# A change to a kernel

A Trainium2 kernel in raw Bass. Each change is traced through the code before it is run; then its result is given, and at the end why.

## The inputs

From the reference program:

~~~python
kernel_name = 'mk_prb_d1_jaxref_r8_34a4c9'
_drawn_inputs = setup_inputs
def setup_inputs(seed: int=0):
    np.random.seed(seed)
    _w = jnp.asarray
    def _L0_attn_setup():
        import jax, jax.numpy as jnp
        import numpy as np
        NUM_HEADS = 16
        HEAD_SIZE = 128
        def _alibi_mask(seq_len: int, num_heads: int) -> jnp.ndarray:
            if num_heads <= 8:
                slopes = jnp.asarray([1.0 / 2.0 ** i for i in range(num_heads)], dtype=jnp.float32)
            else:
                slopes = jnp.asarray([1.0 / 2.0 ** (i / 2.0) for i in range(num_heads)], dtype=jnp.float32)
            i = jnp.arange(seq_len)[:, None]
            j = jnp.arange(seq_len)[None, :]
            base = jnp.where(j <= i, -(i - j).astype(jnp.float32), -jnp.inf)
            return slopes[:, None, None] * base
        key = jax.random.key(seed)
        ks = jax.random.split(key, 5)
        H = 256
        s = 0.02
        return {'x': jax.random.normal(ks[0], (2, 256, H), dtype=jnp.float32), 'qkv_w': jax.random.normal(ks[1], (H, 3 * NUM_HEADS * HEAD_SIZE), dtype=jnp.float32) * s, 'qkv_b': jax.random.normal(ks[2], (3 * NUM_HEADS * HEAD_SIZE,), dtype=jnp.float32) * s, 'out_w': jax.random.normal(ks[3], (NUM_HEADS * HEAD_SIZE, H), dtype=jnp.float32) * s, 'out_b': jax.random.normal(ks[4], (H,), dtype=jnp.float32) * s}
    _L0_attn_in = _L0_attn_setup()
    def _L0_ffn_setup():
        import jax, jax.numpy as jnp
        import numpy as np
        HIDDEN = 256
        INTER = 688
        LUT_SIZE = 16
        def _ghost_linear(x, idx, lut):
            w = lut[idx]
            return jnp.einsum('bsh,oh->bso', x, w)
        key = jax.random.key(seed)
        k_x, k_lut, k_g, k_u, k_d = jax.random.split(key, 5)
        x = jax.random.normal(k_x, (2, 512, HIDDEN), dtype=jnp.float32)
        lut = jax.random.normal(k_lut, (LUT_SIZE,), dtype=jnp.float32) * 0.02
        gate_idx = jax.random.randint(k_g, (INTER, HIDDEN), 0, LUT_SIZE, dtype=jnp.int32)
        up_idx = jax.random.randint(k_u, (INTER, HIDDEN), 0, LUT_SIZE, dtype=jnp.int32)
        down_idx = jax.random.randint(k_d, (HIDDEN, INTER), 0, LUT_SIZE, dtype=jnp.int32)
        return {'x': x, 'lut': lut, 'gate_idx': gate_idx, 'up_idx': up_idx, 'down_idx': down_idx}
    _L0_ffn_in = _L0_ffn_setup()
    _d = {'L0_attn_x': _L0_attn_in['x'], 'L0_attn_qkv_w': _L0_attn_in['qkv_w'], 'L0_attn_qkv_b': _L0_attn_in['qkv_b'], 'L0_attn_out_w': _L0_attn_in['out_w'], 'L0_attn_out_b': _L0_attn_in['out_b'], 'L0_ffn_lut': _L0_ffn_in['lut'], 'L0_ffn_gate_idx': _L0_ffn_in['gate_idx'], 'L0_ffn_up_idx': _L0_ffn_in['up_idx'], 'L0_ffn_down_idx': _L0_ffn_in['down_idx']}
    _x0 = _d['L0_attn_x']
    _d['L0_attn_x'] = jax.random.normal(jax.random.fold_in(jax.random.key(seed), 1), (1, 1024, 256), dtype=_x0.dtype)
    del _x0
    return _d
def setup_inputs(seed=0):
    import zlib
    import numpy as np
    out = dict(_drawn_inputs(seed))
    spreads = {}
    factors = {'L0_attn_qkv_b': 2.88, 'L0_attn_out_b': 2.934}
    for name, (base, spread) in spreads.items():
        noise = np.random.default_rng([zlib.crc32(name.encode()), seed]).standard_normal(out[name].shape)
        drawn = base * np.exp(spread * noise) if base else spread * noise
        out[name] = jnp.asarray(drawn.astype(out[name].dtype))
    for name, factor in factors.items():
        out[name] = (out[name] * factor).astype(out[name].dtype)
    return out
~~~

## The kernel

This version passes the check below. Parts that the changes do not touch are left out, as marked.

~~~python
from contextlib import ExitStack
import concourse.bass as bass
from concourse import mybir
ALU = mybir.AluOpType
ACT = mybir.ActivationFunctionType
F32 = mybir.dt.float32
F32R = mybir.dt.float32r
I32 = mybir.dt.int32
U8 = mybir.dt.uint8
P = 128
S, HID, HEADS, D = 1024, 256, 16, 128
INTER, LUT = 688, 16
EPS = 1e-5
KT = HID // P
NT = S // P
HALF = 512
PAIRS = HEADS // 2
FT = -(-INTER // P)
MASKED = -1.0e38
X_LOADS = slice(0, 2), slice(2, 4), slice(4, NT)
LN_STEPS = 6
WARM_UP = 36, 14
QK_W_AT = 4
V_W_AT = 2
O_W_AT = 6
ALIBI_AT = 3
SUM_AT = 1, 3, 5, 7
FFN_LO_AT = {3: 0, 4: 1, 6: 2, 7: 3}
LAG = 3
BLOCKS_AT = 6
PLACED_HI_AT = 1
PLACED_LO_AT = 1
B32 = 32
BANDS = P // B32
PLACED = 4
BAND = (PLACED + 1) * B32
MOVES = BANDS * BANDS
GROUPS = [-(-(i + 1) // 4) if i != PLACED else 0 for i in range(NT)]
GROUPS_BEFORE = [sum(GROUPS[:i]) for i in range(NT + 1)]
HEAD_GROUPS = GROUPS_BEFORE[NT]
SLOT_W = [(i + 5) * P for i in range(4)]
SLOT_AT = [sum(SLOT_W[:i]) for i in range(4)]
PT_TIGHT, PT_ROW = 384, HALF
PT_WIDE = 0
PT_LAST = PT_WIDE + 4 * PT_ROW
PT_HALF0 = PT_LAST + 3 * PT_TIGHT + HALF
PT_COLS = PT_HALF0 + 3 * PT_TIGHT + HALF
REST = INTER - (FT - 1) * P
UP_AT = -(-REST // 32) * 32
PIECE = 4 * P
DOWN_AT = (FT - 1) * PIECE + KT * P
WF = DOWN_AT + FT * HID
PIECES = -(-WF // PIECE)
TERMS = 4
LUT_PIECE = WF // TERMS
def pt_at(half, j):
    if half == 0:
        return PT_HALF0 + j * PT_TIGHT
    return PT_WIDE + j * PT_ROW if j < 4 else PT_LAST + (j - 4) * PT_TIGHT
def pt_from(half, j):
    return max(0, j - 4 * half) * P
FIRST, STEADY, LAST = "first", "steady", "last"
UNITS = {
# ... lines 64 to 76 left out
        (("k1", 0), ("_out2", 0), ("q1", 1), ("_out3", 2), ("v3", 3), ("_pv1-", 5), ("_pv1", 5), ("pv0", 7)),
    ],
}
TAIL = (("turn", 5), ("placed", PLACED), ("gate_up", 0), ("out", 0), ("out", 1), ("turn", 6), ("gate_up", 1), ("turn", 7),
        ("gate_up", 2), ("pv", 1), ("gate_up", 3), ("out", 2), ("gate_up", 4), ("gate_up", 5),
        ("out", 3), ("gate_up", 6), ("gate_up", 7), ("gate_up", 8), ("gate_up", 9), ("gate_up", 10),
        ("gate_up", 11))
TERM_FIRST_AT = 1, 3, 5, 7
TERM_SECOND_AT = 1, 2, 4, 7
TERM_AT = 0, 2, 4, 7
TERM_LATE_AT = 1, 2, 4, 7
def term_at(kind, p, i):
    if kind == FIRST:
        at = TERM_SECOND_AT if p else TERM_FIRST_AT
    else:
        at = TERM_LATE_AT if (kind, p) == (LAST, 0) else TERM_AT
    return at.index(i) if i in at else None
def units_of(kind, p, begun=False):
    return [(name, step) for name, step in UNITS[kind][p] if begun or name[-1] != "-"]
def is_split(name):
    return "out" not in name
def counted(kind, only):
    return [(p, name) for p in range(2) for name, _ in units_of(kind, p) if only(name)]
def number(n, kind, p, name, only=lambda name: True):
    here = counted(kind, only).index((p, name)) + 1
    per = len(counted(STEADY, only))
    return n * per + 2 + here - (0 if kind == FIRST else per - len(counted(FIRST, only)))
def last_of(n, kind, p, *names):
    names = [name for name, _ in units_of(kind, p) if name in names]
    return number(n, kind, p, names[-1])
def banks_of(i):
    banks = -(-(i + 1) * P // HALF)
    return banks, (i + 1) * P // banks
def bank_of(kind, p, name):
    return (number(0 if kind == FIRST else 2, kind, p, name) - 1) % 2
def block_ffn(nc, x, w_qk, w_v, w_o, b_qkv, b_out, lut, idx, out):
    with ExitStack() as ctx:
        def sb(name, shape, dt=F32):
            return ctx.enter_context(nc.sbuf_tensor(name, shape, dt))
        def sem(name):
            return ctx.enter_context(nc.semaphore(name))
        acc = sb("acc", [P, NT, HID])
        work = sb("work", [P, sum(SLOT_W)])
        work_0 = sb("work_0", [P, P])
        blocks = sb("blocks", [P, BANDS, PLACED + 1, B32])
        xn_t = [sb(f"xn_t_{s}", [P, KT, S], F32R) for s in ("hi", "lo")]
        qk = [sb(f"qk_{s}", [P, 2, 2, S], F32R) for s in ("hi", "lo")]
        v = [sb(f"v_{s}", [P, NT, 2 * D], F32R) for s in ("hi", "lo")]
        p_t = [sb(f"p_t_{s}", [P, PT_COLS], F32R) for s in ("hi", "lo")]
# ... lines 126 to 129 left out
        v_w = [sb(f"v_w_{s}", [P, KT, 2 * D], F32R) for s in ("hi", "lo")]
        o_raw = sb("o_raw", [P, 2, HID])
        o_w = [sb(f"o_w_{s}", [P, 2, HID], F32R) for s in ("hi", "lo")]
        distance = sb("distance", [P, S])
        alibi = sb("alibi", [P, 2, S])
        codes = sb("codes", [P, WF], U8)
        w_ffn = sb("w_ffn", [P, WF])
# ... lines 137 to 139 left out
        bias_now = sb("bias_now", [P, 2, 3])
        table = sb("table", [P, LUT])
        entry = sb("entry", [P, LUT])
        slope = sb("slope", [P, HEADS])
        pad = sb("pad", [P, 4 * NT + 1])
        neg_max = sb("neg_max", [P, 2 * NT])
        row_sum = sb("row_sum", [P, 2 * NT])
        inv_sum = sb("inv_sum", [P, 2 * NT])
        stats = sb("stats", [P, NT, 6])
        moments = sb("moments", [P, NT, 2])
        ln = sb("ln", [P, 3, NT])
        eps = sb("eps", [P, 1])
        ps_s = ctx.enter_context(nc.psum_tensor("ps_s", [P, 2, S], F32))
        ps_t = ctx.enter_context(nc.psum_tensor("ps_t", [P, 2, HALF], F32))
        ps_u = ctx.enter_context(nc.psum_tensor("ps_u", [P, 2, HALF], F32))
# ... lines 155 to 165 left out
        codes_ready, alibi_ready = sem("codes_ready"), sem("alibi_ready")
        scores_masked, inv_ready, p_lo = sem("scores_masked"), sem("inv_ready"), sem("p_lo")
        unit_used, term_ready = sem("unit_used"), sem("term_ready")
        blocks_turned, blocks_moved = sem("blocks_turned"), sem("blocks_moved")
        placed_hi, placed_lo = sem("placed_hi"), sem("placed_lo")
        h_ready, h_lo_done, out_ready = sem("h_ready"), sem("h_lo_done"), sem("out_ready")
        h_padded = sem("h_padded")
        based = sem("based")
        iota_done, made, normed, term_added = sem("iota_done"), sem("made"), sem("normed"), sem("term_added")
        qk_w_lo, v_w_lo, o_w_lo, ffn_w_lo = sem("qk_w_lo"), sem("v_w_lo"), sem("o_w_lo"), sem("ffn_w_lo")
        block = ctx.enter_context(nc.Block())
        xn = work[:, 0:NT * HID].rearrange("p (t h) -> p t h", t=NT)
        def slot(i, width=None):
            if i == 0:
                return work_0[:, :]
            at = SLOT_AT[i % 4]
            return work[:, at:at + (width or (i + 1) * P)]
        def turned(i, g):
            return range(4 * g, min(4 * g + 4, i + 1))
        def p_rows(part, i, g):
            half, js = i // 4, turned(i, g)
            at, step = pt_at(half, js[0]), (PT_ROW if half and g == 0 else PT_TIGHT)
            q = (i % 4) * P
            if step == PT_ROW:
                rows = p_t[part][:, at:at + 4 * step].rearrange("p (j q) -> p j q", q=step)
                return rows[:, 0:len(js), q:q + P]
            end = at + q + P + (len(js) - 1) * step
            rows = p_t[part][:, end - len(js) * step:end].rearrange("p (j q) -> p j q", q=step)
            return rows[:, :, step - P:]
        def placed_raw():
            return work[:, 0:BANDS * BAND].rearrange("p (a j c) -> p j a c", a=BANDS, c=B32)
        def placed_rows(part):
            rows = p_t[part][:, PT_WIDE:PT_WIDE + (PLACED + 1) * PT_ROW].rearrange("p (j q) -> p j q", q=PT_ROW)
            return rows[:, :, 0:P].rearrange("p j (a c) -> p j a c", c=B32)
        def head_no(n, p):
            return 2 * n + p
        def tile_no(n, p, i):
            return n * (2 * NT) + p * NT + i
        def groups_to(n, p, i):
            if i < 0:
                return n * (2 * HEAD_GROUPS) + (p - 1) * HEAD_GROUPS + GROUPS_BEFORE[i + NT + 1]
            return n * (2 * HEAD_GROUPS) + p * HEAD_GROUPS + GROUPS_BEFORE[i + 1]
        def lagged(kind, p, i):
            if i >= LAG:
                return i - LAG
            return None if kind == FIRST and p == 0 else i - LAG + NT
        def parity_of(p, name):
            return 1 - p if name[0] in "n_" else p
        def unit_place(part, p, name):
            pr, c = parity_of(p, name), int(name[-1])
            if "q" in name or "k" in name:
                return qk[part][:, pr, int("k" in name), c * HALF:(c + 1) * HALF]
            if "pv" in name:
                return ctx_t[part][:, pr, c * HALF:(c + 1) * HALF]
            return v[part][:, 2 * c:2 * c + 2, :].rearrange("p t d -> p (t d)")
# ... lines 221 to 225 left out
        def column(tensor, n, p):
            if isinstance(n, int):
                return tensor[:, 2 * n + p:2 * n + p + 1]
            return tensor[:, bass.ds(2 * n + p, 1)]
# ... lines 230 to 236 left out
        def piece_of(piece):
            return piece * PIECE, min(PIECE, WF - piece * PIECE)
        def rows_of(u):
            return slice(0, P if u % FT < FT - 1 else UP_AT)
        def h_tile(part, u):
            at = (u % 4) * HALF
            room = (qk[part][:, 1, :, :], v[part][:, :, :], ctx_t[part][:, :, :])[u // 4]
            return room.rearrange("p a b -> p (a b)")[:, at:at + HALF]
        def silu_tile(u):
            return term[:, (u % 2) * HALF:(u % 2 + 1) * HALF]
        def h_raw(u):
            return alibi[:, 0, (u % 2) * HALF:(u % 2 + 1) * HALF]
# ... lines 249 to 254 left out
        def _(sp):
# ... lines 256 to 269 left out
            sp.wait_ge(v_w_lo, 1)
            sp.dma_start(v_raw[:, :, :], w_v[1]).then_inc(v_landed, 16)
            def move(n, p):
                sp.wait_ge(blocks_turned, head_no(n, p) + 1)
                for a in range(BANDS):
                    for b in range(BANDS):
                        sp.dma_start(work[b * B32:(b + 1) * B32, a * BAND:(a + 1) * BAND],
                                     blocks[a * B32:(a + 1) * B32, b, :, :].rearrange("p j c -> p (j c)")
                                     ).then_inc(blocks_moved, 16)
            def refill(n, to_the_end):
                sp.wait_ge(qk_w_hi, n * 2 + 3)
                sp.wait_ge(qk_w_lo, n * 2 + 3)
                sp.dma_start(qk_raw[:, :, :], w_qk[n * 2 + 3]).then_inc(qk_landed, 16)
                move(n, 0)
                if not to_the_end:
                    sp.wait_ge(v_w_hi, n + 2)
                    sp.wait_ge(v_w_lo, n + 2)
                    sp.dma_start(v_raw[:, :, :], w_v[n + 2]).then_inc(v_landed, 16)
                    sp.wait_ge(qk_w_hi, n * 2 + 4)
                    sp.wait_ge(qk_w_lo, n * 2 + 4)
                    sp.dma_start(qk_raw[:, :, :], w_qk[n * 2 + 4]).then_inc(qk_landed, 16)
                move(n, 1)
                sp.wait_ge(o_w_hi, n + 1)
                sp.wait_ge(o_w_lo, n + 1)
                sp.dma_start(o_raw[:, :, :], w_o[n + 1]).then_inc(o_landed, 16)
# ... lines 295 to 305 left out
        def _(pe):
# ... lines 307 to 310 left out
            def both(tensor, *where):
                return [t[where] for t in tensor]
            def free_bank(no):
                if isinstance(no, int) and no <= 2:
                    return
                pe.wait_ge(unit_used, no - 2)
# ... lines 317 to 331 left out
            def context(bank, pr, c, js):
                tiles = 4 * c + 4
                for j in js:
                    q, at = pt_from(c, j), pt_at(c, j)
                    last = three(ps_u[:, bank, q:HALF],
                                 both(v, slice(None), j, slice(pr * D, pr * D + D)),
                                 both(p_t, slice(None), slice(at + q, at + HALF)),
                                 j == 0, j == tiles - 1)
                if j == tiles - 1:
                    last.then_inc(unit_done, 1)
# ... lines 342 to 349 left out
            def unit(n, kind, p, name):
# ... lines 351 to 361 left out
                elif "pv" in name:
                    pe.wait_ge(p_lo, groups_to(n, p, 3 if c == 0 else -1))
                    if c == 1:
                        pe.wait_ge(placed_lo, head_no(n, p))
                    if p == 0 and c == 0:
                        pe.wait_ge(unit_used, number(n, kind, 0, "v1"))
                    if p == 1 and c == 1:
# ... lines 369 to 400 left out
                                 both(qk, slice(None), p, 1, slice(b * per, b * per + per)), True, True)
                last.then_inc(scores_done, 1)
            def turn(n, p, i, back):
                if i == PLACED:
                    return
                pe.wait_ge(normed, tile_no(n, p, i - NT if back else i) + 1)
                for g in range(GROUPS[i]):
                    room = (GROUPS_BEFORE[i] + g) % 2
                    no = groups_to(n, p, i - NT - 1 if back else i - 1) + g + 1
                    if not (isinstance(no, int) and no <= 2):
                        pe.wait_ge(p_lo, no - 2)
                    for b, j in enumerate(turned(i, g)):
                        last = pe.transpose(ps_t[:, room, b * P:(b + 1) * P],
                                            slot(i)[:, j * P:(j + 1) * P], ident[:, :])
                    last.then_inc(p_turned, 1)
# ... lines 416 to 422 left out
            def keep_warm(times):
                for _ in range(times):
                    pe.transpose(ps_t[:, 0, 0:P], ident[:, :], ident[:, :])
# ... lines 426 to 436 left out
            def pair(n, kind):
                for p in range(2):
                    for i in range(NT):
                        scores(n, kind, p, i)
                        t = lagged(kind, p, i)
                        if t is not None:
                            turn(n, p, t, i < LAG)
                        for name, step in units_of(kind, p, True):
                            if step == i:
                                unit(n, kind, p, name)
# ... lines 447 to 464 left out
            for what, no in TAIL:
# ... lines 466 to 470 left out
                    continue
                elif what == "pv":
                    pe.wait_ge(p_lo, HEADS * HEAD_GROUPS)
                    pe.wait_ge(placed_lo, HEADS)
                    units += 1
                    free_bank(units)
                    context((units - 1) % 2, 1, 1, range(NT))
                else:
                    if no == 0:
                        pe.wait_ge(o_w_hi, PAIRS)
                        pe.wait_ge(o_w_lo, PAIRS)
                    if no in (0, 2):
                        pe.wait_ge(unit_used, units)
# ... lines 484 to 502 left out
        def _(act):
# ... lines 504 to 520 left out
            def hi_of(n, p, name, bank, no):
                act.wait_ge(unit_done, no)
                b = unit_bias(p, name)
                if b is None:
                    act.activation(unit_place(0, p, name), ps_u[:, bank, :], ACT.Copy).then_inc(unit_hi, 1)
                else:
                    act.activation(unit_place(0, p, name), ps_u[:, bank, :], ACT.Identity,
                                   bias=b).then_inc(unit_hi, 1)
# ... lines 529 to 535 left out
            act.wait_ge(v_landed, 16)
            act.activation(v_w[0][:, :, :], v_raw[:, :, :], ACT.Copy).then_inc(v_w_hi, 1)
            def exp(n, p, i):
                act.wait_ge(scores_masked, tile_no(n, p, i) + 1)
                col = p * NT + i
                act.activation(slot(i), slot(i), ACT.Exp, bias=neg_max[:, col:col + 1], scale=-1.0,
                               accum_out=row_sum[:, col:col + 1]).then_inc(exp_done, 1)
            def p_hi_of(n, p, i, back):
                for g in range(GROUPS[i]):
                    room = (GROUPS_BEFORE[i] + g) % 2
                    act.wait_ge(p_turned, groups_to(n, p, i - NT - 1 if back else i - 1) + g + 1)
                    act.activation(p_rows(0, i, g),
                                   ps_t[:, room, 0:len(turned(i, g)) * P].rearrange("p (j q) -> p j q", q=P),
                                   ACT.Copy).then_inc(p_hi, 1)
            def place_hi(n, p):
                act.wait_ge(blocks_moved, head_no(n, p) * (16 * MOVES) + 16 * MOVES)
                act.activation(placed_rows(0), placed_raw(), ACT.Copy).then_inc(placed_hi, 1)
            def pair(n, kind):
                for p in range(2):
                    for i in range(NT):
                        if i == 2 and not (kind == LAST and p == 1):
                            act.wait_ge(bias_ready, 4 * n + 2 * p + 2)
                        if i == 6:
                            act.wait_ge(bias_ready, 4 * n + 2 * p + 1)
                        t = lagged(kind, p, i)
                        if t is not None:
                            p_hi_of(n, p, t, i < LAG)
                        if i == PLACED_HI_AT and not (kind == FIRST and p == 0):
                            place_hi(n, p - 1)
                        for name, step in units_of(kind, p):
                            if step == i and is_split(name):
                                hi_of(n, p, name, bank_of(kind, p, name), number(n, kind, p, name))
                        exp(n, p, i)
                        if kind == FIRST and p == 0 and i % 2 == 0:
                            piece = slice(i // 2 * LUT_PIECE, (i // 2 + 1) * LUT_PIECE)
                            act.wait_ge(idx_landed, 16)
                            act.activation(codes[:, piece], w_ffn[:, piece].bitcast(I32),
                                           ACT.Copy).then_inc(codes_ready, 1)
                        if i == QK_W_AT and kind != LAST:
                            act.wait_ge(qk_landed, n * 32 + (p + 3) * 16)
                            act.wait_ge(unit_done, last_of(n, kind, p, "q1", "k1"))
                            act.activation(qk_w[0][:, p, :, :], qk_raw[:, :, :], ACT.Copy).then_inc(qk_w_hi, 1)
                        if i == V_W_AT and p == 1 and kind != LAST:
                            act.wait_ge(v_landed, n * 16 + 32)
                            act.wait_ge(unit_done, number(n, kind, 1, "v3"))
                            act.activation(v_w[0][:, :, :], v_raw[:, :, :], ACT.Copy).then_inc(v_w_hi, 1)
                        if i == O_W_AT and p == 1:
                            act.wait_ge(o_landed, n * 16 + 16)
                            if kind != FIRST:
                                act.wait_ge(unit_done, number(n, kind, 1, "_out3"))
                            act.activation(o_w[0][:, :, :], o_raw[:, :, :], ACT.Copy).then_inc(o_w_hi, 1)
                        if 3 <= i < 7 and kind == LAST and p == 1:
                            ffn_w_hi_of(i - 3)
# ... lines 589 to 595 left out
            def silu_of(u):
                act.wait_ge(gate_up_done, u + 1)
                if u < 2:
                    act.wait_ge(term_added, (HEADS - 1) * TERMS)
                else:
                    act.wait_ge(h_ready, u - 1)
                rows = rows_of(u)
                act.activation(silu_tile(u)[rows, :], ps_s[rows, u % 2, 0:HALF], ACT.Silu).then_inc(silu_done, 1)
            def h_hi_of(u):
                rows = rows_of(u)
                act.wait_ge(h_ready, u + 1)
                act.activation(h_tile(0, u)[rows, :], h_raw(u)[rows, :], ACT.Copy).then_inc(h_hi_done, 1)
            act.activation(pad[:, 4 * NT:], eps[:, :], ACT.Silu)
            units = number(PAIRS - 1, LAST, 1, "pv0")
            for what, no in TAIL:
                if what == "turn":
                    p_hi_of(PAIRS, 0, no, True)
                elif what == "placed":
                    place_hi(PAIRS - 1, 1)
                elif what == "gate_up":
                    silu_of(no)
                    if no > 0:
# ... lines 618 to 628 left out
        def _(dve):
# ... lines 630 to 665 left out
            def xn_lo_of(c, kks=range(KT)):
                at = slice(c * HALF, (c + 1) * HALF)
                for kk in kks:
                    dve.wait_ge(xn_hi, KT * c + kk + 1)
                    dve.tensor_tensor(xn_t[1][:, kk, at], ps_s[:, kk, at], xn_t[0][:, kk, at].bitcast(F32),
                                      ALU.subtract).then_inc(xn_lo, 1)
# ... lines 672 to 675 left out
            def lo_of(n, p, name, bank, no):
                dve.wait_ge(unit_hi, no)
                b, hi = unit_bias(p, name), unit_place(0, p, name).bitcast(F32)
                if b is None:
                    dve.tensor_tensor(unit_place(1, p, name), ps_u[:, bank, :], hi,
                                      ALU.subtract).then_inc(unit_used, 1)
                else:
                    dve.scalar_tensor_tensor(unit_place(1, p, name), ps_u[:, bank, :], b, hi,
                                             ALU.add, ALU.subtract).then_inc(unit_used, 1)
            def make_alibi(n, p, parity):
                dve.tensor_scalar(alibi[:, parity, :], distance[:, :], column(slope, n, p), None,
                                  ALU.mult).then_inc(alibi_ready, 1)
            dve.wait_ge(bias_ready, 1)
            lo_of(0, 0, "q0", 0, 1)
            xn_lo_of(1)
            lo_of(0, 0, "k0", 1, 2)
            dve.wait_ge(made, 4 + HEADS)
            make_alibi(0, 0, 0)
            lo_of(0, 0, "q1", 0, 3)
            def mask(n, kind, p, i):
                dve.wait_ge(scores_done, tile_no(n, p, i) + 1)
                if i == 0:
                    dve.wait_ge(alibi_ready, 2 * n + p + 1)
                if i == 0 and not (kind == FIRST and p == 0):
                    dve.wait_ge(p_turned, groups_to(n, p, i - NT))
                elif i > 4 or not (i == 4 or kind == FIRST and p == 0):
                    dve.wait_ge(p_turned, groups_to(n, p, i - 4))
                width, col = (i + 1) * P, p * NT + i
                dve.memset(pad[:, col:col + 1], 0.0)
                banks, per = banks_of(i)
                made_of = ps_s[:, i % 2, :].rearrange("p (b c) -> p b c", c=HALF)[:, 0:banks, 0:per]
                dve.tensor_tensor_reduce(slot(i).rearrange("p (b c) -> p b c", b=banks), made_of,
                                         alibi[:, p, S - width:S].rearrange("p (b c) -> p b c", b=banks),
                                         -1.0, 3.0e38, ALU.add, ALU.min,
                                         neg_max[:, col:col + 1]).then_inc(scores_masked, 1)
            def look_up(n, kind, p, part):
                piece = slice(part * LUT_PIECE, (part + 1) * LUT_PIECE)
                if kind == FIRST and p == 0:
                    dve.wait_ge(codes_ready, part + 1)
                elif not (kind == FIRST and part == 0):
                    dve.wait_ge(term_added, n * (2 * TERMS) + (p - 1) * TERMS + part)
                target = w_ffn[:, piece] if kind == FIRST and p == 0 else term[:, :]
                if kind == FIRST and p == 0:
                    dve.wait_ge(small_landed, 16)
                dve.tensor_scalar(target, codes[:, piece], column(entry, n, p), column(table, n, p),
                                  ALU.is_equal, ALU.mult).then_inc(term_ready, 1)
            def invert(n, p, i):
                dve.wait_ge(exp_done, tile_no(n, p, i) + 1)
                col = (p * NT + i) % (2 * NT)
                dve.reciprocal(inv_sum[:, col:col + 1], row_sum[:, col:col + 1]).then_inc(inv_ready, 1)
            def p_lo_of(n, p, i, back):
                for g in range(GROUPS[i]):
                    room = (GROUPS_BEFORE[i] + g) % 2
                    dve.wait_ge(p_hi, groups_to(n, p, i - NT - 1 if back else i - 1) + g + 1)
                    dve.tensor_tensor(p_rows(1, i, g),
                                      ps_t[:, room, 0:len(turned(i, g)) * P].rearrange("p (j q) -> p j q", q=P),
                                      p_rows(0, i, g).bitcast(F32), ALU.subtract).then_inc(p_lo, 1)
            def turn_blocks(n, p):
                dve.wait_ge(normed, tile_no(n, p, PLACED) + 1)
                if not (isinstance(n, int) and n == 0 and p == 0):
                    dve.wait_ge(blocks_moved, head_no(n, p) * (16 * MOVES))
                dve.transpose(blocks[:, :, :, :].rearrange("p b j c -> p j b c"),
                              slot(PLACED).rearrange("p (j b c) -> p j b c", b=BANDS, c=B32)).then_inc(blocks_turned, 1)
            def place_lo(n, p):
                dve.wait_ge(placed_hi, head_no(n, p) + 1)
                dve.tensor_tensor(placed_rows(1), placed_raw(), placed_rows(0).bitcast(F32),
                                  ALU.subtract).then_inc(placed_lo, 1)
            def add_out(c, bank, no):
                dve.wait_ge(unit_done, no)
                dve.wait_ge(unit_used, no - 1)
                dve.wait_ge(based, 16)
                rows = acc[:, 2 * c:2 * c + 2, :].rearrange("p t h -> p (t h)")
                dve.tensor_tensor(rows, ps_u[:, bank, :], rows, ALU.add).then_inc(unit_used, 1)
            def pair(n, kind):
                for p in range(2):
                    for i in range(NT):
                        last_head = kind == LAST and p == 1
                        mask(n, kind, p, i)
                        if not (kind == FIRST and p == 0 and i == 0):
                            invert(n, p, i - 1)
                        t = lagged(kind, p, i)
                        if t is not None:
                            p_lo_of(n, p, t, i < LAG)
                        if i == PLACED_LO_AT and not (kind == FIRST and p == 0):
                            place_lo(n, p - 1)
                        if i == BLOCKS_AT:
                            turn_blocks(n, p)
                        if i == NT - 1:
                            look_up(n, kind, p, term_at(kind, p, i))
                        if i == 1 and not last_head:
                            next_bias(n, p + 1, 1 - p, slice(0, 2))
                        if i == 2 and not last_head:
                            dve.wait_ge(bias_ready, 4 * n + 2 * p + 2)
                        if i == 5 and not last_head:
                            if not (kind == FIRST and p == 0):
                                dve.wait_ge(unit_used, number(n, kind, p, "_pv1"))
                            next_bias(n, p + 1, 1 - p, slice(2, 3))
                        if i == 6:
                            dve.wait_ge(bias_ready, 4 * n + 2 * p + 1)
                        for name, step in units_of(kind, p):
                            if step != i:
                                continue
                            if is_split(name):
                                lo_of(n, p, name, bank_of(kind, p, name), number(n, kind, p, name, is_split))
                            else:
                                add_out(int(name[-1]), bank_of(kind, p, name), number(n, kind, p, name))
                        if term_at(kind, p, i) is not None and i < NT - 1:
                            look_up(n, kind, p, term_at(kind, p, i))
                        if i == ALIBI_AT and not last_head:
                            make_alibi(n, p + 1, 1 - p)
            all_pairs(dve, pair)
            def hidden(u):
                dve.wait_ge(silu_done, u + 1)
                if u >= 2:
                    dve.wait_ge(h_lo_done, u - 1)
                rows = rows_of(u)
                up = (ps_s[:, u % 2, HALF:2 * HALF] if u % FT < FT - 1
                      else ps_s[UP_AT:2 * UP_AT, u % 2, 0:HALF])
                dve.tensor_tensor(h_raw(u)[rows, :], up, silu_tile(u)[rows, :], ALU.mult).then_inc(h_ready, 1)
            def h_lo_of(u):
                rows = rows_of(u)
# ... lines 797 to 801 left out
            for what, no in TAIL:
                if what == "turn":
                    p_lo_of(PAIRS, 0, no, True)
                elif what == "placed":
                    place_lo(PAIRS - 1, 1)
                elif what == "gate_up":
                    hidden(no)
                    if no > 0:
# ... lines 810 to 823 left out
        def _(pool):
            pool.memset(eps[:, :], EPS).then_inc(made, 1)
            pool.memset(ident[:, :], 0.0).then_inc(made, 1)
            pool.wait_ge(made, 2)
            pool.affine_select(out=ident[:, :], in_=ident[:, :], compare_op=ALU.not_equal, fill=1.0, base=0,
                               pattern=[[-1, P]], channel_multiplier=1).then_inc(made, 1)
            pool.iota(distance[:, :], pattern=[[1, S]], base=-(S - P), channel_multiplier=-1,
                      allow_small_or_imprecise_dtypes=True).then_inc(iota_done, 1)
            pool.wait_ge(iota_done, 1)
            pool.affine_select(out=distance[:, :], in_=distance[:, :], compare_op=ALU.is_ge, fill=MASKED,
                               base=S - P, pattern=[[-1, S]], channel_multiplier=1).then_inc(made, 1)
            for h in range(HEADS):
                pool.memset(slope[:, h:h + 1], 1.0 / 2.0 ** (h / 2.0)).then_inc(made, 1)
            pool.iota(entry[:, :], pattern=[[1, LUT]], base=0, channel_multiplier=0,
                      allow_small_or_imprecise_dtypes=True).then_inc(made, 1)
            def qk_lo(no, parity):
                pool.wait_ge(qk_w_hi, no)
                pool.tensor_tensor(qk_w[1][:, parity, :, :], qk_raw[:, :, :], qk_w[0][:, parity, :, :].bitcast(F32),
                                   ALU.subtract).then_inc(qk_w_lo, 1)
            def v_lo(no):
                pool.wait_ge(v_w_hi, no)
                pool.tensor_tensor(v_w[1][:, :, :], v_raw[:, :, :], v_w[0][:, :, :].bitcast(F32),
                                   ALU.subtract).then_inc(v_w_lo, 1)
            qk_lo(1, 0)
            pool.wait_ge(xn_ready, NT)
            pool.dma_start(acc[:, :, :], b_out.partition_broadcast(P).unsqueeze(1).broadcast_to((P, NT, HID)), accum_op=ALU.add).then_inc(based, 16)
            qk_lo(2, 1)
# ... lines 851 to 857 left out
            def pair(n, kind):
                for p in range(2):
                    for i in range(NT):
                        if not (kind == FIRST and p == 0 and i == 0):
                            norm(n, p, i - 1)
                        if i == QK_W_AT and kind != LAST:
                            qk_lo(2 * n + p + 3, p)
                        if i == V_W_AT and p == 1 and kind != LAST:
                            v_lo(n + 2)
                        if i == O_W_AT and p == 1:
                            pool.wait_ge(o_w_hi, n + 1)
                            pool.tensor_tensor(o_w[1][:, :, :], o_raw[:, :, :], o_w[0][:, :, :].bitcast(F32),
                                               ALU.subtract).then_inc(o_w_lo, 1)
                        if not (kind == FIRST and p == 0) and i in SUM_AT:
                            part = SUM_AT.index(i)
                            pool.wait_ge(term_ready, n * (2 * TERMS) + p * TERMS + part + 1)
                            if kind != FIRST:
                                pool.wait_ge(term_added, n * (2 * TERMS) + (p - 2) * TERMS + part + 1)
                            piece = w_ffn[:, part * LUT_PIECE:(part + 1) * LUT_PIECE]
                            pool.tensor_tensor(piece, piece, term[:, :], ALU.add).then_inc(term_added, 1)
                        if i in FFN_LO_AT and kind == LAST and p == 1:
                            ffn_lo(FFN_LO_AT[i])
# ... lines 880 to 893 left out
def kernel(**inputs):
# ... lines 895 to 897 left out
    def heads(w, per):
        return w.reshape(KT, P, HEADS // per, per * D).transpose(2, 1, 0, 3)
# ... lines 900 to 909 left out
        rows = np.asarray(inputs[f"L0_ffn_{name}_idx"])
# ... lines 911 to 913 left out
    to = idx[:, DOWN_AT:].reshape(P, FT, HID)
# ... lines 915 to 923 left out
    args = [nc.dram_tensor(name, a.shape, mybir.dt.from_np(a.dtype), kind="ExternalInput").ap()
            for name, a in arrays.items()]
    out = nc.dram_tensor("out", (S, HID), F32, kind="ExternalOutput").ap()
# ... lines 927 to 930 left out
~~~

## The check

Each version is built for the chip and then run in the instruction-level simulator with its race detector on. The run must end, and the outputs must be finite and agree with the reference within bounds. A version can fail by a data race, a semaphore race, a deadlock, NaN or inf, wrong values, a read of memory that it has not written, or a refusal by the build. The simulator fills memory that was never written with NaN and refuses most reads of bytes that still belong to an earlier tile.

## Change 1, to the kernel above

~~~diff
--- before.py
+++ after.py
@@ -27,24 +27,22 @@
 SUM_AT = 1, 3, 5, 7
 FFN_LO_AT = {3: 0, 4: 1, 6: 2, 7: 3}
 LAG = 3
-BLOCKS_AT = 6
-PLACED_HI_AT = 1
-PLACED_LO_AT = 1
+BLOCKS_AT = 6, 7
+PLACED_HI_AT = 1, 2
+PLACED_LO_AT = 1, 2
 B32 = 32
 BANDS = P // B32
-PLACED = 4
-BAND = (PLACED + 1) * B32
+PLACED = 4, 5
+BLOCK_COLS = sum(i + 1 for i in PLACED) * P
 MOVES = BANDS * BANDS
-GROUPS = [-(-(i + 1) // 4) if i != PLACED else 0 for i in range(NT)]
+GROUPS = [-(-(i + 1) // 4) if i not in PLACED else 0 for i in range(NT)]
 GROUPS_BEFORE = [sum(GROUPS[:i]) for i in range(NT + 1)]
 HEAD_GROUPS = GROUPS_BEFORE[NT]
 SLOT_W = [(i + 5) * P for i in range(4)]
 SLOT_AT = [sum(SLOT_W[:i]) for i in range(4)]
-PT_TIGHT, PT_ROW = 384, HALF
-PT_WIDE = 0
-PT_LAST = PT_WIDE + 4 * PT_ROW
-PT_HALF0 = PT_LAST + 3 * PT_TIGHT + HALF
-PT_COLS = PT_HALF0 + 3 * PT_TIGHT + HALF
+PT_ROW = HALF
+PT_BACK = HALF + P
+PT_COLS = (NT + 1) * PT_ROW
 REST = INTER - (FT - 1) * P
 UP_AT = -(-REST // 32) * 32
 PIECE = 4 * P
@@ -55,8 +53,8 @@
 LUT_PIECE = WF // TERMS
 def pt_at(half, j):
     if half == 0:
-        return PT_HALF0 + j * PT_TIGHT
-    return PT_WIDE + j * PT_ROW if j < 4 else PT_LAST + (j - 4) * PT_TIGHT
+        return NT * PT_ROW - j * PT_BACK
+    return j * PT_ROW
 def pt_from(half, j):
     return max(0, j - 4 * half) * P
 FIRST, STEADY, LAST = "first", "steady", "last"
@@ -77,7 +75,7 @@
         (("k1", 0), ("_out2", 0), ("q1", 1), ("_out3", 2), ("v3", 3), ("_pv1-", 5), ("_pv1", 5), ("pv0", 7)),
     ],
 }
-TAIL = (("turn", 5), ("placed", PLACED), ("gate_up", 0), ("out", 0), ("out", 1), ("turn", 6), ("gate_up", 1), ("turn", 7),
+TAIL = (("placed", 4), ("placed", 5), ("gate_up", 0), ("out", 0), ("out", 1), ("turn", 6), ("gate_up", 1), ("turn", 7),
         ("gate_up", 2), ("pv", 1), ("gate_up", 3), ("out", 2), ("gate_up", 4), ("gate_up", 5),
         ("out", 3), ("gate_up", 6), ("gate_up", 7), ("gate_up", 8), ("gate_up", 9), ("gate_up", 10),
         ("gate_up", 11))
@@ -117,8 +115,8 @@
             return ctx.enter_context(nc.semaphore(name))
         acc = sb("acc", [P, NT, HID])
         work = sb("work", [P, sum(SLOT_W)])
-        work_0 = sb("work_0", [P, P])
-        blocks = sb("blocks", [P, BANDS, PLACED + 1, B32])
+        work_low = sb("work_low", [P, 3 * P])
+        blocks = sb("blocks", [P, BLOCK_COLS])
         xn_t = [sb(f"xn_t_{s}", [P, KT, S], F32R) for s in ("hi", "lo")]
         qk = [sb(f"qk_{s}", [P, 2, 2, S], F32R) for s in ("hi", "lo")]
         v = [sb(f"v_{s}", [P, NT, 2 * D], F32R) for s in ("hi", "lo")]
@@ -166,7 +164,8 @@
         codes_ready, alibi_ready = sem("codes_ready"), sem("alibi_ready")
         scores_masked, inv_ready, p_lo = sem("scores_masked"), sem("inv_ready"), sem("p_lo")
         unit_used, term_ready = sem("unit_used"), sem("term_ready")
-        blocks_turned, blocks_moved = sem("blocks_turned"), sem("blocks_moved")
+        blocks_turned = sem("blocks_turned")
+        blocks_moved = [sem(f"blocks_{i}_moved") for i in PLACED]
         placed_hi, placed_lo = sem("placed_hi"), sem("placed_lo")
         h_ready, h_lo_done, out_ready = sem("h_ready"), sem("h_lo_done"), sem("out_ready")
         h_padded = sem("h_padded")
@@ -176,27 +175,30 @@
         block = ctx.enter_context(nc.Block())
         xn = work[:, 0:NT * HID].rearrange("p (t h) -> p t h", t=NT)
         def slot(i, width=None):
-            if i == 0:
-                return work_0[:, :]
+            if i < 2:
+                return work_low[:, i * P:i * P + (i + 1) * P]
             at = SLOT_AT[i % 4]
             return work[:, at:at + (width or (i + 1) * P)]
         def turned(i, g):
-            return range(4 * g, min(4 * g + 4, i + 1))
+            return range(4 * g, min(4 * g + 4, i + 1)) if i >= 4 else range(i, -1, -1)
         def p_rows(part, i, g):
-            half, js = i // 4, turned(i, g)
-            at, step = pt_at(half, js[0]), (PT_ROW if half and g == 0 else PT_TIGHT)
-            q = (i % 4) * P
-            if step == PT_ROW:
-                rows = p_t[part][:, at:at + 4 * step].rearrange("p (j q) -> p j q", q=step)
-                return rows[:, 0:len(js), q:q + P]
-            end = at + q + P + (len(js) - 1) * step
-            rows = p_t[part][:, end - len(js) * step:end].rearrange("p (j q) -> p j q", q=step)
-            return rows[:, :, step - P:]
-        def placed_raw():
-            return work[:, 0:BANDS * BAND].rearrange("p (a j c) -> p j a c", a=BANDS, c=B32)
-        def placed_rows(part):
-            rows = p_t[part][:, PT_WIDE:PT_WIDE + (PLACED + 1) * PT_ROW].rearrange("p (j q) -> p j q", q=PT_ROW)
-            return rows[:, :, 0:P].rearrange("p j (a c) -> p j a c", c=B32)
+            js, q = turned(i, g), (i % 4) * P
+            if i >= 4:
+                at = pt_at(1, js[0]) + q
+                rows = p_t[part][:, at:at + len(js) * PT_ROW].rearrange("p (j q) -> p j q", q=PT_ROW)
+                return rows[:, :, 0:P]
+            end = pt_at(0, 0) + q + P
+            rows = p_t[part][:, end - len(js) * PT_BACK:end].rearrange("p (j q) -> p j q", q=PT_BACK)
+            return rows[:, :, PT_BACK - P:]
+        def placed_raw(i):
+            return slot(i).rearrange("p (a j c) -> p j a c", a=BANDS, c=B32)
+        def placed_rows(part, i):
+            rows = p_t[part][:, 0:(i + 1) * PT_ROW].rearrange("p (j q) -> p j q", q=PT_ROW)
+            q = (i - 4) * P
+            return rows[:, :, q:q + P].rearrange("p j (a c) -> p j a c", c=B32)
+        def blocks_of(i):
+            at = (i - 4) * (PLACED[0] + 1) * P
+            return blocks[:, at:at + (i + 1) * P].rearrange("p (b j c) -> p b j c", b=BANDS, c=B32)
         def head_no(n, p):
             return 2 * n + p
         def tile_no(n, p, i):
@@ -270,12 +272,14 @@
             sp.wait_ge(v_w_lo, 1)
             sp.dma_start(v_raw[:, :, :], w_v[1]).then_inc(v_landed, 16)
             def move(n, p):
-                sp.wait_ge(blocks_turned, head_no(n, p) + 1)
-                for a in range(BANDS):
-                    for b in range(BANDS):
-                        sp.dma_start(work[b * B32:(b + 1) * B32, a * BAND:(a + 1) * BAND],
-                                     blocks[a * B32:(a + 1) * B32, b, :, :].rearrange("p j c -> p (j c)")
-                                     ).then_inc(blocks_moved, 16)
+                for t, i in enumerate(PLACED):
+                    sp.wait_ge(blocks_turned, head_no(n, p) * len(PLACED) + t + 1)
+                    band = (i + 1) * B32
+                    for a in range(BANDS):
+                        for b in range(BANDS):
+                            sp.dma_start(slot(i)[b * B32:(b + 1) * B32, a * band:(a + 1) * band],
+                                         blocks_of(i)[a * B32:(a + 1) * B32, b, :, :].rearrange("p j c -> p (j c)")
+                                         ).then_inc(blocks_moved[t], 16)
             def refill(n, to_the_end):
                 sp.wait_ge(qk_w_hi, n * 2 + 3)
                 sp.wait_ge(qk_w_lo, n * 2 + 3)
@@ -362,7 +366,7 @@
                 elif "pv" in name:
                     pe.wait_ge(p_lo, groups_to(n, p, 3 if c == 0 else -1))
                     if c == 1:
-                        pe.wait_ge(placed_lo, head_no(n, p))
+                        pe.wait_ge(placed_lo, head_no(n, p) * len(PLACED))
                     if p == 0 and c == 0:
                         pe.wait_ge(unit_used, number(n, kind, 0, "v1"))
                     if p == 1 and c == 1:
@@ -401,7 +405,7 @@
                                  both(qk, slice(None), p, 1, slice(b * per, b * per + per)), True, True)
                 last.then_inc(scores_done, 1)
             def turn(n, p, i, back):
-                if i == PLACED:
+                if i in PLACED:
                     return
                 pe.wait_ge(normed, tile_no(n, p, i - NT if back else i) + 1)
                 for g in range(GROUPS[i]):
@@ -471,7 +475,7 @@
                     continue
                 elif what == "pv":
                     pe.wait_ge(p_lo, HEADS * HEAD_GROUPS)
-                    pe.wait_ge(placed_lo, HEADS)
+                    pe.wait_ge(placed_lo, HEADS * len(PLACED))
                     units += 1
                     free_bank(units)
                     context((units - 1) % 2, 1, 1, range(NT))
@@ -547,9 +551,10 @@
                     act.activation(p_rows(0, i, g),
                                    ps_t[:, room, 0:len(turned(i, g)) * P].rearrange("p (j q) -> p j q", q=P),
                                    ACT.Copy).then_inc(p_hi, 1)
-            def place_hi(n, p):
-                act.wait_ge(blocks_moved, head_no(n, p) * (16 * MOVES) + 16 * MOVES)
-                act.activation(placed_rows(0), placed_raw(), ACT.Copy).then_inc(placed_hi, 1)
+            def place_hi(n, p, t):
+                i = PLACED[t]
+                act.wait_ge(blocks_moved[t], head_no(n, p) * (16 * MOVES) + 16 * MOVES)
+                act.activation(placed_rows(0, i), placed_raw(i), ACT.Copy).then_inc(placed_hi, 1)
             def pair(n, kind):
                 for p in range(2):
                     for i in range(NT):
@@ -560,8 +565,9 @@
                         t = lagged(kind, p, i)
                         if t is not None:
                             p_hi_of(n, p, t, i < LAG)
-                        if i == PLACED_HI_AT and not (kind == FIRST and p == 0):
-                            place_hi(n, p - 1)
+                        for t in range(len(PLACED)):
+                            if i == PLACED_HI_AT[t] and not (kind == FIRST and p == 0):
+                                place_hi(n, p - 1, t)
                         for name, step in units_of(kind, p):
                             if step == i and is_split(name):
                                 hi_of(n, p, name, bank_of(kind, p, name), number(n, kind, p, name))
@@ -611,7 +617,7 @@
                 if what == "turn":
                     p_hi_of(PAIRS, 0, no, True)
                 elif what == "placed":
-                    place_hi(PAIRS - 1, 1)
+                    place_hi(PAIRS - 1, 1, PLACED.index(no))
                 elif what == "gate_up":
                     silu_of(no)
                     if no > 0:
@@ -696,9 +702,9 @@
                 dve.wait_ge(scores_done, tile_no(n, p, i) + 1)
                 if i == 0:
                     dve.wait_ge(alibi_ready, 2 * n + p + 1)
-                if i == 0 and not (kind == FIRST and p == 0):
+                if i < 2 and not (kind == FIRST and p == 0):
                     dve.wait_ge(p_turned, groups_to(n, p, i - NT))
-                elif i > 4 or not (i == 4 or kind == FIRST and p == 0):
+                elif i >= 6 or i in (2, 3) and not (kind == FIRST and p == 0):
                     dve.wait_ge(p_turned, groups_to(n, p, i - 4))
                 width, col = (i + 1) * P, p * NT + i
                 dve.memset(pad[:, col:col + 1], 0.0)
@@ -730,15 +736,17 @@
                     dve.tensor_tensor(p_rows(1, i, g),
                                       ps_t[:, room, 0:len(turned(i, g)) * P].rearrange("p (j q) -> p j q", q=P),
                                       p_rows(0, i, g).bitcast(F32), ALU.subtract).then_inc(p_lo, 1)
-            def turn_blocks(n, p):
-                dve.wait_ge(normed, tile_no(n, p, PLACED) + 1)
+            def turn_blocks(n, p, t):
+                i = PLACED[t]
+                dve.wait_ge(normed, tile_no(n, p, i) + 1)
                 if not (isinstance(n, int) and n == 0 and p == 0):
-                    dve.wait_ge(blocks_moved, head_no(n, p) * (16 * MOVES))
-                dve.transpose(blocks[:, :, :, :].rearrange("p b j c -> p j b c"),
-                              slot(PLACED).rearrange("p (j b c) -> p j b c", b=BANDS, c=B32)).then_inc(blocks_turned, 1)
-            def place_lo(n, p):
-                dve.wait_ge(placed_hi, head_no(n, p) + 1)
-                dve.tensor_tensor(placed_rows(1), placed_raw(), placed_rows(0).bitcast(F32),
+                    dve.wait_ge(blocks_moved[t], head_no(n, p) * (16 * MOVES))
+                dve.transpose(blocks_of(i).rearrange("p b j c -> p j b c"),
+                              slot(i).rearrange("p (j b c) -> p j b c", b=BANDS, c=B32)).then_inc(blocks_turned, 1)
+            def place_lo(n, p, t):
+                i = PLACED[t]
+                dve.wait_ge(placed_hi, head_no(n, p) * len(PLACED) + t + 1)
+                dve.tensor_tensor(placed_rows(1, i), placed_raw(i), placed_rows(0, i).bitcast(F32),
                                   ALU.subtract).then_inc(placed_lo, 1)
             def add_out(c, bank, no):
                 dve.wait_ge(unit_done, no)
@@ -756,10 +764,14 @@
                         t = lagged(kind, p, i)
                         if t is not None:
                             p_lo_of(n, p, t, i < LAG)
-                        if i == PLACED_LO_AT and not (kind == FIRST and p == 0):
-                            place_lo(n, p - 1)
-                        if i == BLOCKS_AT:
-                            turn_blocks(n, p)
+                        for t in range(len(PLACED)):
+                            if i == PLACED_LO_AT[t] and not (kind == FIRST and p == 0):
+                                place_lo(n, p - 1, t)
+                        for t in range(len(PLACED)):
+                            if i == BLOCKS_AT[t]:
+                                turn_blocks(n, p, t)
+                            elif i == BLOCKS_AT[t] - NT and not (kind == FIRST and p == 0):
+                                turn_blocks(n, p - 1, t)
                         if i == NT - 1:
                             look_up(n, kind, p, term_at(kind, p, i))
                         if i == 1 and not last_head:
@@ -803,7 +815,7 @@
                 if what == "turn":
                     p_lo_of(PAIRS, 0, no, True)
                 elif what == "placed":
-                    place_lo(PAIRS - 1, 1)
+                    place_lo(PAIRS - 1, 1, PLACED.index(no))
                 elif what == "gate_up":
                     hidden(no)
                     if no > 0:
~~~

### Trace

1. The diff, in order.
- Constants: `PLACED` becomes 4, 5; `GROUPS` becomes 1,1,1,1,0,0,2,2, so `GROUPS_BEFORE` is 0,1,2,3,4,4,4,6,8 and `HEAD_GROUPS` 8 (was 10).
- `p_t` layout: `PT_COLS` 5376 to 4608, with new `pt_at`.
- `TAIL`: the turn of tile 5 becomes a second "placed".
- `work_low` (384 columns) replaces `work_0` (128); `blocks` grows from 640 to 1408 columns.
- `blocks_moved` becomes two semaphores.
- `slot`, `turned`, `p_rows`, `placed_raw`, `placed_rows` and `blocks_of` are rewritten.
- SP `move` does 32 DMAs per head.
- PE: `placed_lo` thresholds double, and `turn` skips 4 and 5.
- ACT `place_hi` and DVE `place_lo`, `turn_blocks` take an index t.
- DVE `mask` waits change.

2. Space per partition: `work_low` +1024 bytes, `blocks` +3072, two `p_t` tensors −768·4 each, so −6144. The net is −2048 bytes. One more semaphore is small against the 256 on the core, of which some are reserved.

3. Do the two halves of `p_t` overlap? Half 1 uses row j from `pt_from`: 0:512, 512:1024, 1024:1536, 1536:2048, 2048:2560, 2688:3072, 3328:3584, 3968:4096. Half 0 starts at 4096, 3456, 2816, 2176 and, with its own offset, uses 4096:4608, 3584:3968, 3072:3328, 2560:2688. These fill exactly the holes of rows 5, 6 and 7, so the halves are disjoint.

4. Does `p_rows` hit those addresses? For i=3, end = 4096+384+128 = 4608 and start = 4608−4·640 = 2048; the blocks are at 2560, 3200, 3840, 4480, which is `pt_at(0, j)+384` for j = 3,2,1,0. `turned(3, 0)` is also 3,2,1,0, and PE fills `ps_t` by `enumerate(turned(i, g))`, so the order matches. For i=0 the block is 4096:4224. For i=7, g=1, at = 2432 and the view ends at 4480, under 4608; its j=7 block is 3968:4096. For i=6, g=1, j=6 lands at 3328. All are in bounds.

5. `placed_rows`: i=4 takes q=0 of rows 0..4, i=5 takes q=128 of rows 0..5, with j=5 at 2688:2816. With tiles 6 and 7 this covers what `context` reads for half 1.

6. Which slots share bytes? `SLOT_AT` is 0, 640, 1408, 2304. Slots 0 and 1 are now `work_low` 0:128 and 128:384. Slot 4 is `work` 0:640 and slot 5 is 640:1408, both unshared by other tiles. Slots 2/6 share 1408, slots 3/7 share 2304. Tile 5 can therefore stay in place from step 7 into the next head's step 2.

7. Are the `mask` waits sufficient? For i=0 and 1, `groups_to(n, p, i - NT)` reads `GROUPS_BEFORE[1]`=1 and `[2]`=2 of the previous head: tile 0 and tile 1 turned. For i=2, `groups_to(n, p, -2)` gives 6, which is after tile 6; for i=3 it gives 8, after tile 7. For i=6, 3 covers tile 2; for i=7, 4 covers tile 3. PE turns these at steps 1, 2, 5 and 6, ahead of or at the needed step.

8. `mask` at i=4 and 5 lost the `p_turned` wait for slot 5. Who last used slot 5? DMA wrote it, ACT `place_hi` read it, and DVE `place_lo` read it at step 2 after `placed_hi`. `mask(5)` comes three steps later on DVE; this is a write after a read, and in between DVE's `invert` at step 4 waits `exp_done` of tile 3, for which ACT had waited `scores_masked` of tile 3, raised after `place_lo`. ACT's read and the DMA writes are covered by `dve.wait_ge(placed_hi, head_no(n, p) * len(PLACED) + t + 1)`.

9. First head: slot 5 overlaps `xn` (0:2048), and the old wait is gone. `xn_lo_of(1)` waits `xn_hi` up to 4 on DVE before any mask; `xn_hi` follows the transposes of `xn` into PSUM. This orders the reads of `xn` before `mask(5)`; `turn_x` itself is left out, and so is the body of `xn_hi_of`.

10. The move chain. `turn_blocks(n, p, 0)` runs at step 6, waiting `normed` for tile 4, and t=1 at step 7 for tile 5. Pool does `norm(n, p, i - 1)` at the start of step 6 for tile 5, after DVE's `invert` of 5 at step 6. `blocks_of` is 0:640 and 640:1408. Bands are 160 and 192 columns, times 4 = 640 and 768, equal to the slot widths, so the 16 DMAs write all of the slot. The permutation p j b c to p j a c is the old one with j of 5 or 6. Data and coverage agree.

11. Semaphore race on the moves? Each tile has its own counter, 256 per head. ACT waits `head·256 + 256`, the full total. The next increments of `blocks_moved[t]` follow a later `blocks_turned`, itself after DVE waited `head_no(n, p) * (16 * MOVES)`. Would one shared counter have mixed two tiles? It would, and `blocks_moved[t]` avoids it. `blocks_turned` waits 2·head+t+1, matching DVE's order 4 then 5. `placed_hi` rises twice per head in the same order.

12. Deadlock: could ACT at step 2 of p=1, in `place_hi(n, 0, 1)`, block SP? SP's `move(n, 0)` needs the earlier `qk_w` waits (ACT step 4 of p=0) and DVE step 7 of p=0. The SP wait on `v_w_hi` comes after it. For p=1, SP first needs `qk_w_hi` 2n+4, set at ACT step 4, before DVE steps 6 and 7. Pool's step 6 `norm` precedes its `o_w_hi` wait, and its sum at step 5 needs a look-up DVE made at step 4. No cycle appears.

13. PE's `_pv1` waits `placed_lo` ≥ 2·head, which includes t=1 at DVE step 2; the wait on `p_lo` for tile 7 is at that same step already. The tail waits 32 and 128 = 16·8. "placed" appears twice and ACT/DVE use `PLACED.index(no)`.

14. Write after read in `p_t`: may `place_hi` of tile 5 at step 2 hit an unread half 1? ACT's unit `_pv1` makes it wait `unit_done` at step 5 of the preceding head in the printed LAST list; the steps of the other kinds are left out, but tile 5 was formerly written even earlier, at step 0. The write has moved later, inside the same window.

15. PSUM rooms: `(GROUPS_BEFORE[i] + g) % 2` continues across heads since 8 is even, and PE waits `p_lo` of no−2. The reuse of `t` as a loop variable on ACT and DVE comes after its use as the lagged tile.

16. `all_pairs`, `norm`, `ffn_w`, parts of `unit` and parts of the tail are left out.

17. The riskiest new access is tile 5 staying in `work` 640:1408 across heads; it is closed by `slot` placing tile 1 in `work_low` and by the `placed_hi` wait before `place_lo`. No fault was found, so the forecast is that the version passes.

Verdict before the run: it passes the check (chance of passing: 83 in 100).

### Result

The version passed the check.

## Why change 1 passed

A near version read memory that it had not written, or went out of bounds:

~~~text
RuntimeError: Attempt to read data for sbuf tensor p_t_hi (id: 16) accessed memory that's partially uninitialized
~~~

From that version to this one (the hunks that bear on the fault; 4 others are left out):

~~~diff
--- before.py
+++ after.py
@@ -41,9 +41,7 @@
 SLOT_W = [(i + 5) * P for i in range(4)]
 SLOT_AT = [sum(SLOT_W[:i]) for i in range(4)]
-PT_TIGHT, PT_ROW = 384, HALF
-PT_WIDE = 0
-PT_LAST = PT_WIDE + 5 * PT_ROW
-PT_HALF0 = PT_LAST + 2 * PT_TIGHT + HALF
-PT_COLS = PT_HALF0 + 3 * PT_TIGHT + HALF
+PT_ROW = HALF
+PT_BACK = HALF + P
+PT_COLS = (NT + 1) * PT_ROW
 REST = INTER - (FT - 1) * P
 UP_AT = -(-REST // 32) * 32
@@ -56,6 +54,6 @@
 def pt_at(half, j):
     if half == 0:
-        return PT_HALF0 + j * PT_TIGHT
-    return PT_WIDE + j * PT_ROW if j < 5 else PT_LAST + (j - 5) * PT_TIGHT
+        return NT * PT_ROW - j * PT_BACK
+    return j * PT_ROW
 def pt_from(half, j):
     return max(0, j - 4 * half) * P
@@ -181,19 +181,18 @@
             return work[:, at:at + (width or (i + 1) * P)]
         def turned(i, g):
-            return range(4 * g, min(4 * g + 4, i + 1))
+            return range(4 * g, min(4 * g + 4, i + 1)) if i >= 4 else range(i, -1, -1)
         def p_rows(part, i, g):
-            half, js = i // 4, turned(i, g)
-            at, step = pt_at(half, js[0]), (PT_ROW if half and g == 0 else PT_TIGHT)
-            q = (i % 4) * P
-            if step == PT_ROW:
-                rows = p_t[part][:, at:at + 4 * step].rearrange("p (j q) -> p j q", q=step)
-                return rows[:, 0:len(js), q:q + P]
-            end = at + q + P + (len(js) - 1) * step
-            rows = p_t[part][:, end - len(js) * step:end].rearrange("p (j q) -> p j q", q=step)
-            return rows[:, :, step - P:]
+            js, q = turned(i, g), (i % 4) * P
+            if i >= 4:
+                at = pt_at(1, js[0]) + q
+                rows = p_t[part][:, at:at + len(js) * PT_ROW].rearrange("p (j q) -> p j q", q=PT_ROW)
+                return rows[:, :, 0:P]
+            end = pt_at(0, 0) + q + P
+            rows = p_t[part][:, end - len(js) * PT_BACK:end].rearrange("p (j q) -> p j q", q=PT_BACK)
+            return rows[:, :, PT_BACK - P:]
         def placed_raw(i):
             return slot(i).rearrange("p (a j c) -> p j a c", a=BANDS, c=B32)
         def placed_rows(part, i):
-            rows = p_t[part][:, PT_WIDE:PT_WIDE + (i + 1) * PT_ROW].rearrange("p (j q) -> p j q", q=PT_ROW)
+            rows = p_t[part][:, 0:(i + 1) * PT_ROW].rearrange("p (j q) -> p j q", q=PT_ROW)
             q = (i - 4) * P
             return rows[:, :, q:q + P].rearrange("p j (a c) -> p j a c", c=B32)
~~~

The place most easily broken is the agreement between `pt_at`, which tells `context` where to read, and `p_rows`, which says where tiles are written.

In the near version half 1 put rows j<5 512 columns apart and later rows 384 apart. Its `p_rows` used one step of 384 for the whole group j=4..7. From row 4 (2048) to row 5 (2560) the true step is 512.

Tile 7 was therefore written at 2432, 2816, 3200, 3584, while `pt_at` plus 384 gives 2432, 2944, 3328, 3712. Tile 6 went to 2304, 2688, 3072 instead of 2304, 2816, 3200. `context` reads row 5 at 2688:3072, and no write reached 2944:3072. The message names `p_t_hi` as partially uninitialized; that this row's read raised it is likely, since the message names no instruction.

Here `return j * PT_ROW` gives half 1 one step, and `rearrange("p (j q) -> p j q", q=PT_ROW)` uses the same one. Half 0 runs backwards by `PT_BACK` in both. In the earlier passing kernel the step changed between j=3 and j=4, exactly between two groups, which protected the same single-step view. The rule comes from the code and the message: every column read must lie in a written block.

On a chip. No chip run of this version is shown, and a pass in the simulator leaves that open.

The trace in hindsight. The forecast was right. Steps 3 to 5 decided it: they compare the addresses `p_rows` and `placed_rows` write with those `context` reads, block by block, and the numbers recount correctly. Step 17 names the work slot of tile 5 as riskiest, while the near run broke in `p_t`.

Step 8 is false in "`mask` at i=4 and 5 lost the `p_turned` wait": the old condition `i > 4 or not (i == 4 or ...)` gave i=4 no wait, so only i=5 lost one.

Step 9 leans partly on `turn_x` and step 14 on unprinted unit lists. The pass settles both for the simulator, along with the deadlock doubt of step 12.

To carry over. When a packed buffer's row pitch changes at some row, check that no strided view crosses that row: list every block each writer's view produces and compare it with the reader's address function.
